# A change to a kernel

A Trainium2 kernel in Tile for eight cores. Each change is traced through the code before it is run; then its result is given, and at the end why.

## The inputs

From the reference program:

~~~python
kernel_name = 'mk_xattn_ffn_d1_seqx_r8_e41e6f'
~~~

The reference program's inputs, by name, type and shape, before any split over the cores:

~~~text
x: bfloat16 [32, 64, 256]
ctx_2048: bfloat16 [32, 64, 256]
L0_ffn_gate_kernel: bfloat16 [256, 8]
L0_ffn_w0_kernel: bfloat16 [8, 256, 512]
L0_ffn_w1_kernel: bfloat16 [8, 256, 512]
L0_ffn_wo_kernel: bfloat16 [8, 512, 256]
~~~

## The kernel

This version passes the check below.

~~~python
import numpy as np
from concourse import mybir, bass
ACT = mybir.ActivationFunctionType
ALU = mybir.AluOpType
AX = mybir.AxisListType
BF = mybir.dt.bfloat16
F32 = mybir.dt.float32
I32 = mybir.dt.int32
NE, D, M = 8, 256, 512
NT, NH, C = 2, 16, 64
NWARM = 6
SAFE = 60.0
def input_shard_spec():
    m = ("core_a", "core_b", "hbm")
    return {"x": (m, None, None), "ctx_2048": (m, None, None)}
def _consts():
    p = np.arange(128)
    ident = np.eye(128)
    tri = (p[:, None] < p[None, :]).astype(np.float32) - 256.0 * np.eye(128)
    hm = (p[:, None] // 8 == np.arange(NH)[None, :]).astype(np.float32)
    iota = np.broadcast_to(np.arange(C) - 256.0, (128, C))
    ones = np.full((128, 128), 1.0 / D)
    blk = (p[:, None] // 8 == p[None, :] // 8).astype(np.float32)
    low = np.broadcast_to(np.tril(np.ones((NE, NE)), -1).reshape(1, -1), (128, NE * NE))
    return hm, np.concatenate([ident, tri, iota, ones, blk, low], axis=1)
def kernel(tc, ins, outs):
    nc = tc.nc
    x, ctx = ins["x"], ins["ctx_2048"]
    gate, w0, w1, wo = (ins["L0_ffn_" + n + "_kernel"] for n in ("gate", "w0", "w1", "wo"))
    out = outs[0]
    import ml_dtypes
    hm_np, k_np = _consts()
    kd = nc.inline_tensor(k_np.astype(ml_dtypes.bfloat16), name="kconst")
    hd = nc.inline_tensor(hm_np.astype(np.float32), name="kheads")
    KW = k_np.shape[1]
    ENG = mybir.EngineType
    with tc.tile_pool(name="cst", bufs=1) as cst, tc.tile_pool(name="wts", bufs=1) as wts, \
            tc.tile_pool(name="act", bufs=1) as act, tc.tile_pool(name="pt", bufs=4) as ptp, \
            tc.tile_pool(name="ps", bufs=3, space=bass.MemoryType.PSUM) as ps, \
            tc.tile_pool(name="po", bufs=1, space=bass.MemoryType.PSUM) as po, \
            tc.tile_pool(name="pm", bufs=1, space=bass.MemoryType.PSUM) as pm:
        xs = act.tile([128, NT, 256], BF, name="xs")
        cs = act.tile([128, NT, 256], BF, name="cs")
        kc = cst.tile([128, KW], BF, name="kc")
        hm = cst.tile([128, NH], F32, name="hm")
        gb = wts.tile([128, 2, NE], BF, name="gb")
        xv = x[:, :, :].flatten_outer_dims().rearrange("(t p) d -> p t d", t=NT)
        cv = ctx[:, :, :].flatten_outer_dims().rearrange("(t p) d -> p t d", t=NT)
        nc.sync.dma_start(out=xs[:, 0], in_=xv[:, 0])
        nc.scalar.dma_start(out=cs[:], in_=cv)
        nc.sync.dma_start(out=hm[:], in_=hd[:, :])
        nc.sync.dma_start(out=xs[:, 1], in_=xv[:, 1])
        nc.sync.dma_start(out=kc[:], in_=kd[:, :])
        nc.sync.dma_start(out=gb[:], in_=gate[:, :].rearrange("(k p) e -> p k e", p=128))
        ident, tri = kc[:, 0:128], kc[:, 128:256]
        iota, ones, blk = kc[:, 256:256 + C], kc[:, 256 + C:384 + C], kc[:, 384 + C:512 + C]
        low = kc[:, 512 + C:512 + C + NE * NE].rearrange("p (a b) -> p a b", a=NE)
        w0s, w1s, wos = [], [], []
        wall = [wts.tile([128, NE * 1024], BF, name=f"wall{i}") for i in range(3)]
        for e in range(NE):
            a, b, c = (w[:, e * 1024:(e + 1) * 1024].rearrange("p (k m) -> p k m", k=k)
                       for w, k in zip(wall, (2, 2, 4)))
            nc.sync.dma_start(out=a, in_=w0[e].rearrange("(k p) m -> p k m", p=128))
            nc.sync.dma_start(out=b, in_=w1[e].rearrange("(k p) m -> p k m", p=128))
            nc.sync.dma_start(out=c, in_=wo[e].rearrange("(k p) d -> p k d", p=128))
            w0s.append(a), w1s.append(b), wos.append(c)
        warm = cst.tile([128, 512], BF, name="warm")
        e0 = cst.tile([128, 2], F32, name="e0")
        eps = cst.tile([128, 1], F32, name="eps")
        q = act.tile([128, NT, 256], BF, name="q")
        kma = [act.tile([128, NH * 256], BF, name=f"km{t}") for t in range(NT)]
        kms = [[kma[t][:, h * 256:(h + 1) * 256] for h in range(NH)] for t in range(NT)]
        vTa = act.tile([128, NT, 2, NH, 9], BF, name="vT")
        vT = [vTa[:, t] for t in range(NT)]
        xT = [act.tile([128, 2, 128], BF, name=f"xT{t}") for t in range(NT)]
        gh = wts.tile([128, 2, NE], BF, name="gh")
        gl = wts.tile([128, 2, NE], BF, name="gl")
        mv = [act.tile([128, 2], F32, name=f"mv{t}") for t in range(NT)]
        rs = [act.tile([128, 1], F32, name=f"rs{t}") for t in range(NT)]
        xg = [[act.tile([128, NE, C], BF, name=f"xg{t}{c}") for c in range(2)] for t in range(NT)]
        DT = [act.tile([128, 4, 128], BF, name=f"DT{t}") for t in range(NT)]
        mine = [act.tile([128, 256], BF, name=f"mine{t}") for t in range(3)]
        every = [act.tile([128, 8, 256], BF, name=f"every{t}") for t in range(3)]
        V, A, G, PE = nc.vector, nc.scalar, nc.gpsimd, nc.tensor
        def stats(src, dst, tag):
            st = act.tile([128, 6], F32, name="st" + tag)
            V.bn_stats(st[:], src)
            yield
            V.bn_aggr(dst, st[:])
        def rsqrt_steps(dst, var, tag):
            v = act.tile([128, 1], F32, name="v" + tag)
            y = act.tile([128, 1], F32, name="y" + tag)
            z = act.tile([128, 1], F32, name="z" + tag)
            a = act.tile([128, 1], F32, name="a" + tag)
            b = act.tile([128, 1], F32, name="b" + tag)
            V.tensor_scalar(v[:], var, 1e-5, 256.0, ALU.add, ALU.mult)
            yield
            V.tensor_scalar(y[:].bitcast(I32), v[:].bitcast(I32), -0.5, float(0x5F3759DF), ALU.mult, ALU.add)
            yield
            V.scalar_tensor_tensor(a[:], y[:], v[:], y[:], ALU.mult, ALU.mult)
            yield
            V.scalar_tensor_tensor(z[:], a[:], -3.0, y[:], ALU.add, ALU.mult)
            yield
            V.scalar_tensor_tensor(b[:], z[:], v[:], z[:], ALU.mult, ALU.mult)
            yield
            V.scalar_tensor_tensor(dst, b[:], -12.0, z[:], ALU.add, ALU.mult)
        def mkq(t):
            V.tensor_scalar(q[:, t], xs[:, t], mv[t][:, 0:1], rs[t][:], ALU.subtract, ALU.mult)
        def mkkm(t, h, eng=V):
            eng.tensor_scalar_mul(kms[t][h], cs[:, t, :], hm[:, h:h + 1])
        def mkT(src, tag):
            tp = (pm if tag == "m" else po).tile([128, NT, 2, 128], BF, name="tp", tag=tag)
            for t in range(NT):
                for c in range(2):
                    PE.transpose(tp[:, t, c, :], src[:, t, c * 128:(c + 1) * 128], ident)
            return tp
        def cpv(tp, t):
            V.tensor_copy(vT[t][:, :, :, 0:8], tp[:, t].rearrange("p c (h e) -> p c h e", e=8))
        def mkgate():
            gm = pm.tile([128, NE], F32, name="gm", tag="m")
            gf = wts.tile([128, 2, NE], F32, name="gf")
            for c in range(2):
                PE.matmul(gm[:], ones, gb[:, c, :], start=c == 0, stop=c == 1)
            V.tensor_tensor(gf[:], gb[:], gm[:].unsqueeze(1).broadcast_to([128, 2, NE]), ALU.subtract)
            V.tensor_copy(gh[:], gf[:])
            V.tensor_tensor(gl[:], gf[:], gh[:], ALU.subtract)
        class Chain:
            def __init__(self, t, ops):
                self.t, self.ops = t, ops
            def norm(self):
                t, ops = self.t, self.ops
                rc = act.tile([128, 2, NH], F32, name=f"rc{t}")
                on = act.tile([128, 2, NH, 8], BF, name=f"on{t}")
                V.reciprocal(rc[:], ops[:, :, :, 8])
                V.tensor_tensor(on[:], ops[:, :, :, 0:8],
                                rc[:].unsqueeze(3).broadcast_to([128, 2, NH, 8]), ALU.mult)
                self.onf = on[:].rearrange("p c h e -> p c (h e)")
            def resid(self):
                t = self.t
                tgt = pm.tile([128, 256], F32, name="xps", tag="m")
                for mc in range(2):
                    o = tgt[:, mc * 128:(mc + 1) * 128]
                    PE.matmul(o, xT[t][:, mc], ident, start=mc == 0, stop=False, skip_group_check=True)
                    PE.matmul(o, self.onf[:, mc], ident, start=False, stop=True, skip_group_check=True)
                self.x1 = tgt[:]
                if t == 0:
                    x1 = act.tile([128, 256], F32, name="x1")
                    V.tensor_copy(x1[:], tgt[:])
                    self.x1 = x1[:]
            def small(self, shape, dt, name):
                if self.t == 0:
                    return pm.tile(shape, dt, name=name, tag="m")
                return po.tile(shape, dt, name=name, tag="o")
            def logit(self):
                t = self.t
                self.lg = self.small([128, NE], F32, "lg")
                k = 0
                for src in (xT[t][:], self.onf):
                    for c in range(2):
                        for g in (gh, gl):
                            PE.matmul(self.lg[:], src[:, c, :], g[:, c, :], start=k == 0, stop=k == 7)
                            k += 1
            def top2(self):
                t = self.t
                self.L = act.tile([128, NE], F32, name=f"L{t}")
                self.mx = act.tile([128, 8], F32, name=f"mx{t}")
                self.mask = act.tile([128, NE], BF, name=f"mask{t}")
                self.mv2 = act.tile([128, 2], F32, name=f"mv2{t}")
                self.rs2 = act.tile([128, 1], F32, name=f"rs2{t}")
                sg = stats(self.x1, self.mv2[:], f"h{t}")
                next(sg)
                V.tensor_copy(self.L[:], self.lg[:])
                next(sg, None)
                V.max(self.mx[:], self.L[:])
                self.rq = rsqrt_steps(self.rs2[:], self.mv2[:, 1:2], f"h{t}")
                next(self.rq)
                V.tensor_scalar(self.mask[:], self.L[:], self.mx[:, 1:2], None, ALU.is_ge)
                next(self.rq)
            def rank(self):
                self.pp = self.small([128, NE], F32, "pp")
                PE.matmul(self.pp[:], tri, self.mask[:], start=True, stop=True)
            def onehot(self):
                t = self.t
                next(self.rq)
                self.Dm = act.tile([128, NE, C], BF, name=f"D{t}")
                V.scalar_tensor_tensor(self.Dm[:], iota.unsqueeze(1).broadcast_to([128, NE, C]), 0.0,
                                       self.pp[:].unsqueeze(2).broadcast_to([128, NE, C]),
                                       ALU.add, ALU.is_equal, accum_out=placed[:, t:t + 1])
                next(self.rq)
            def xhat(self):
                t = self.t
                next(self.rq)
                next(self.rq, None)
                self.xh = act.tile([128, 256], BF, name=f"xh{t}")
                V.tensor_scalar(self.xh[:], self.x1, self.mv2[:, 0:1], self.rs2[:], ALU.subtract, ALU.mult)
                self.dd = act.tile([128, 1], F32, name=f"dd{t}")
                V.scalar_tensor_tensor(self.dd[:], self.mx[:, 0:1], self.mx[:, 1:2], self.rs2[:],
                                       ALU.subtract, ALU.mult)
            def gather(self):
                t = self.t
                xps = []
                for c in range(2):
                    xp = ps.tile([128, NE, C], F32, name="xp", tag="s")
                    PE.matmul(xp[:].rearrange("p e s -> p (e s)"), self.xh[:, c * 128:(c + 1) * 128],
                              self.Dm[:].rearrange("p e s -> p (e s)"), start=True, stop=True)
                    if t == 0 or c == 1:
                        V.tensor_copy(xg[t][c][:], xp[:])
                    else:
                        A.copy(xg[t][c][:], xp[:])
            def weight(self):
                t = self.t
                th = act.tile([128, 1], F32, name=f"th{t}")
                A.activation(th[:], self.dd[:], ACT.Tanh, scale=0.5)
                self.th = th
            def weight2(self):
                t, th = self.t, self.th
                c2 = act.tile([128, 1], F32, name=f"c2{t}")
                cw = act.tile([128, NE], F32, name=f"cw{t}")
                G.tensor_scalar(c2[:], th[:], -0.5, 0.5, ALU.mult, ALU.add)
                G.tensor_scalar(cw[:], self.L[:], self.mx[:, 0:1], th[:], ALU.is_ge, ALU.mult)
                cwb = act.tile([128, NE], BF, name=f"cwb{t}")
                G.tensor_scalar(cwb[:], cw[:], c2[:], None, ALU.add)
                self.Dw = act.tile([128, NE, C], BF, name=f"Dw{t}")
                G.tensor_tensor(self.Dw[:], self.Dm[:], cwb[:].unsqueeze(2).broadcast_to([128, NE, C]), ALU.mult)
            def dtr(self):
                t = self.t
                pool, tag = (po, "o") if t == 0 else (pm, "m")
                dt_ = pool.tile([128, 4, 128], BF, name="dt_", tag=tag)
                for k in range(4):
                    PE.transpose(dt_[:, k], self.Dw[:, 2 * k:2 * k + 2, :].rearrange("p e s -> p (e s)"), ident)
                A.copy(DT[t][:], dt_[:])
        class Moe:
            def __init__(self, t):
                self.t = t
                self.hp, self.its = {}, {}
                self.ysb = [act.tile([128, 256], BF, name=f"ysb{t}{k}") for k in range(4)]
                self.acc = None
            def h(self, k, hs=(0, 1)):
                t = self.t
                hp = ps.tile([128, 2, 2, 2, 2, C], F32, name="hp", tag="s")
                for b in hs:
                    self.hp[k, b] = hp
                    for wi, ws in ((0, w0s), (1, w1s)):
                        for j in range(2):
                            e = 2 * k + j
                            for mm in range(2):
                                mc = 2 * b + mm
                                for c in range(2):
                                    PE.matmul(hp[:, wi, b, mm, j, :], ws[e][:, c, mc * 128:(mc + 1) * 128],
                                              xg[t][c][:, e, :], start=c == 0, stop=c == 1)
            def gs(self, k, hs=(0, 1)):
                si = ptp.tile([128, 2, 2, 2, C], BF, name="si")
                lo, hi = hs[0], hs[-1] + 1
                A.activation(si[:, lo:hi], self.hp[k, lo][:, 0, lo:hi], ACT.Silu)
                self.its[k, lo] = si
            def gm(self, k, hs=(0, 1)):
                lo, hi = hs[0], hs[-1] + 1
                it = ptp.tile([128, 2, 2, 2, C], BF, name="it")
                V.tensor_tensor(it[:, lo:hi], self.its[k, lo][:, lo:hi], self.hp[k, lo][:, 1, lo:hi], ALU.mult)
                for b in hs:
                    self.its[k, b] = it
            def g(self, k, hs=(0, 1)):
                self.gs(k, hs)
                self.gm(k, hs)
            def y(self, k, hs=(0, 1)):
                if hs[0] == 0:
                    self.yp = ps.tile([128, 256], F32, name="yp", tag="s")
                yp = self.yp[:]
                for b in hs:
                    for mm in range(2):
                        mc = 2 * b + mm
                        for j in range(2):
                            PE.matmul(yp[j * 64:(j + 1) * 64, :], self.its[k, b][:, b, mm, j, :],
                                      wos[2 * k + j][:, mc, :], start=mc == 0, stop=mc == 3)
                if hs[-1] == 1:
                    A.copy(self.ysb[k][:], yp)
            def parts(self):
                if self.t == 0:
                    return [(self.acc[0], slice(0, 128))]
                return [(self.acc[0], slice(0, 64)), (self.acc[1], slice(64, 128))]
            def base(self, onf):
                self.acc = [po.tile([128, 256], F32, name="acc", tag="o")]
                if self.t == 1:
                    self.acc.append(pm.tile([128, 256], F32, name="accb", tag="m"))
                for acc, p in self.parts():
                    PE.matmul(acc[p], ident[:, p], xs[:, self.t], start=True, stop=False, skip_group_check=True)
                for mc in range(2):
                    for acc, p in self.parts():
                        PE.matmul(acc[p, mc * 128:(mc + 1) * 128], onf[:, mc, p], ident,
                                  start=False, stop=False, skip_group_check=True)
            def s(self, k):
                for acc, p in self.parts():
                    PE.matmul(acc[p], DT[self.t][:, k, p], self.ysb[k][:], start=False, stop=k == 3,
                              skip_group_check=True)
            def fin(self):
                if self.t == 0:
                    V.tensor_copy(mine[0][:], self.acc[0][:])
                else:
                    A.copy(mine[2][64:128], self.acc[1][64:128])
                    V.tensor_copy(mine[1][0:64], self.acc[0][0:64])
        placed = act.tile([128, NT], F32, name="placed")
        ok = act.tile([128, 4], F32, name="ok")
        okp = act.tile([128, 1], BF, name="okp")
        peak = act.tile([128, 2, NT], F32, name="peak")
        bnd = act.tile([128, NT], F32, name="bnd")
        flag = act.tile([128, 1], I32, name="flag")
        def square(i, src):
            sq = act.tile([128, NT, 256], BF, name=f"sq{i}")
            V.tensor_tensor(sq[:], src[:], src[:], ALU.mult)
            return sq
        def bound(i, sq):
            nb = pm.tile([128, NT, 256], F32, name="nb", tag="m")
            PE.matmul(nb[:].rearrange("p t d -> p (t d)"), blk, sq[:].rearrange("p t d -> p (t d)"),
                      start=True, stop=True)
            V.tensor_reduce(peak[:, i], nb[:], AX.X, ALU.max)
        def verdict():
            G.tensor_tensor(bnd[:], peak[:, 0], peak[:, 1], ALU.mult)
            G.tensor_scalar(ok[:, 0:2], bnd[:], 8.0 * SAFE * SAFE, None, ALU.is_le)
            G.tensor_scalar(ok[:, 2:4], placed[:], 2.0, None, ALU.is_equal)
            G.tensor_tensor(ok[:, 0:2], ok[:, 0:2], ok[:, 2:4], ALU.mult)
            G.tensor_tensor(okp[:], ok[:, 0:1], ok[:, 1:2], ALU.mult)
        def raise_flag():
            fl = pm.tile([128, 1], F32, name="fl", tag="m")
            PE.matmul(fl[:], ones, okp[:], start=True, stop=True)
            V.tensor_scalar(flag[:], fl[:], 0.5, None, ALU.not_equal)
        def keepwarm(n):
            kw = ps.tile([128, 512], F32, name="kw", tag="s")
            for _ in range(n):
                PE.matmul(kw[:], warm[:, 0:128], warm[:], start=True, stop=True)
        def slow():
            with tc.tile_pool(name="sl", bufs=1) as sl:
                def T(shape, name, dt=F32):
                    return sl.tile(shape, dt, name="z" + name)
                sc = 8.0 ** -0.5
                o_all = T([128, NT, 2, NH * 9], "o")
                smx = T([128, 2 * NT], "mx")
                pr = T([128, 2 * NT, 2, 128], "pr", BF)
                pT = T([128, 2 * NT, 2, 128], "pT", BF)
                s_ps = ps.tile([128, 2 * NT, 256], F32, name="s_ps", tag="s")
                t_ps = ps.tile([128, 2 * NT, 2, 128], BF, name="t_ps", tag="s")
                a_ps = ps.tile([128, 2 * NT, 9], F32, name="a_ps", tag="s")
                with tc.For_i(0, NH, 1) as h:
                    for i in range(2 * NT):
                        t, mc = divmod(i, 2)
                        PE.matmul(s_ps[:, i], q[:, t, mc * 128:(mc + 1) * 128], kma[t][:, bass.ds(h * 256, 256)],
                                  start=True, stop=True)
                    V.tensor_reduce(smx[:], s_ps[:], AX.X, ALU.max)
                    V.tensor_scalar(smx[:], smx[:], -sc, None, ALU.mult)
                    for i in range(2 * NT):
                        A.activation(pr[:, i].rearrange("p c n -> p (c n)"), s_ps[:, i], ACT.Exp,
                                     bias=smx[:, i:i + 1], scale=sc)
                    for i in range(2 * NT):
                        for c in range(2):
                            PE.transpose(t_ps[:, i, c], pr[:, i, c], ident)
                    V.tensor_copy(pT[:], t_ps[:])
                    for i in range(2 * NT):
                        for c in range(2):
                            vv = vT[i // 2][:, c].rearrange("p h e -> p (h e)")
                            PE.matmul(a_ps[:, i], pT[:, i, c], vv[:, bass.ds(h * 9, 9)], start=c == 0, stop=c == 1)
                    V.tensor_copy(o_all[:].rearrange("p t m f -> p (t m) f")[:, :, bass.ds(h * 9, 9)], a_ps[:])
                rc = T([128, 2 * NT, NH], "rc")
                on = T([128, 2 * NT, NH, 8], "on", BF)
                ov_ = o_all[:].rearrange("p t m (h e) -> p (t m) h e", e=9)
                V.reciprocal(rc[:], ov_[:, :, :, 8])
                V.tensor_tensor(on[:], ov_[:, :, :, 0:8],
                                rc[:].unsqueeze(3).broadcast_to([128, 2 * NT, NH, 8]), ALU.mult)
                onf = on[:].rearrange("p (t c) h e -> p t c (h e)", c=2)
                x_ps = ps.tile([128, NT, 256], F32, name="x_ps", tag="s")
                l_ps = ps.tile([128, NT, NE], F32, name="l_ps", tag="s")
                for t in range(NT):
                    for mc in range(2):
                        o = x_ps[:, t, mc * 128:(mc + 1) * 128]
                        PE.matmul(o, xT[t][:, mc], ident, start=True, stop=False)
                        PE.matmul(o, onf[:, t, mc], ident, start=False, stop=True)
                    k = 0
                    for src in (xT[t][:], onf[:, t]):
                        for c in range(2):
                            for g in (gh, gl):
                                PE.matmul(l_ps[:, t], src[:, c, :], g[:, c, :], start=k == 0, stop=k == 7)
                                k += 1
                xx = T([128, NT, 256], "xx")
                L = T([128, NT, NE], "L")
                V.tensor_copy(xx[:], x_ps[:])
                V.tensor_copy(L[:], l_ps[:])
                smv, srs = T([128, NT, 2], "mv"), T([128, NT], "rs")
                xh = T([128, NT, 256], "xh", BF)
                for t in range(NT):
                    for _ in stats(xx[:, t], smv[:, t], f"z{t}"):
                        pass
                    for _ in rsqrt_steps(srs[:, t:t + 1], smv[:, t, 1:2], f"z{t}"):
                        pass
                    V.tensor_scalar(xh[:, t], xx[:, t], smv[:, t, 0:1], srs[:, t:t + 1], ALU.subtract, ALU.mult)
                gt, eq = T([128, NE, NE], "gt"), T([128, NE, NE], "eq")
                rank = T([128, NT, NE], "rk")
                for t in range(NT):
                    other = L[:, t].unsqueeze(1).broadcast_to([128, NE, NE])
                    this = L[:, t].unsqueeze(2).broadcast_to([128, NE, NE])
                    V.tensor_tensor(gt[:], other, this, ALU.is_gt)
                    V.tensor_tensor(eq[:], other, this, ALU.is_equal)
                    V.tensor_tensor(eq[:], eq[:], low, ALU.mult)
                    V.tensor_tensor(gt[:], gt[:], eq[:], ALU.add)
                    V.tensor_reduce(rank[:, t], gt[:], AX.X, ALU.add)
                sel = [T([128, NT, NE], f"sel{r}") for r in range(2)]
                val = [T([128, NT], f"val{r}") for r in range(2)]
                tmp = T([128, NT, NE], "tmp")
                for r in range(2):
                    V.tensor_scalar(sel[r][:], rank[:], float(r), None, ALU.is_equal)
                    V.tensor_tensor(tmp[:], sel[r][:], L[:], ALU.mult)
                    V.tensor_reduce(val[r][:], tmp[:], AX.X, ALU.add)
                dd, cw = T([128, NT], "dd"), T([128, NT, NE], "cw")
                V.tensor_tensor(dd[:], val[0][:], val[1][:], ALU.subtract)
                V.tensor_tensor(dd[:], dd[:], srs[:], ALU.mult)
                A.activation(dd[:], dd[:], ACT.Tanh, scale=0.5)
                V.tensor_scalar(val[0][:], dd[:], 0.5, 0.5, ALU.mult, ALU.add)
                V.tensor_scalar(val[1][:], dd[:], -0.5, 0.5, ALU.mult, ALU.add)
                for r in range(2):
                    V.tensor_tensor(sel[r][:], sel[r][:], val[r][:].unsqueeze(2).broadcast_to([128, NT, NE]), ALU.mult)
                V.tensor_tensor(cw[:], sel[0][:], sel[1][:], ALU.add)
                xh_ps = ps.tile([128, 2, NT, 128], BF, name="xh_ps", tag="s")
                for t in range(NT):
                    for c in range(2):
                        PE.transpose(xh_ps[:, c, t], xh[:, t, c * 128:(c + 1) * 128], ident)
                xhT = T([128, 2, 256], "xT", BF)
                V.tensor_copy(xhT[:], xh_ps[:].rearrange("p c t k -> p c (t k)"))
                hp = [ps.tile([128, 2, 2, 256], F32, name=f"shp{b}", tag="s") for b in range(2)]
                y_ps = ps.tile([128, NT, 256], F32, name="y_ps", tag="s")
                si, it = T([128, 2, 256], "si", BF), T([128, 4, 256], "it", BF)
                with tc.For_i(0, NE, 1) as e:
                    for b in range(2):
                        for wi in range(2):
                            for mm in range(2):
                                for c in range(2):
                                    off = c * M + (2 * b + mm) * 128
                                    PE.matmul(hp[b][:, wi, mm], wall[wi][:, bass.ds(e * 1024 + off, 128)], xhT[:, c],
                                              start=c == 0, stop=c == 1)
                        A.activation(si[:], hp[b][:, 0], ACT.Silu)
                        V.tensor_tensor(it[:, 2 * b:2 * b + 2], si[:], hp[b][:, 1], ALU.mult)
                    for t in range(NT):
                        for mc in range(4):
                            PE.matmul(y_ps[:, t], it[:, mc, t * 128:(t + 1) * 128],
                                      wall[2][:, bass.ds(e * 1024 + mc * D, D)], start=mc == 0, stop=mc == 3)
                    for t in range(NT):
                        V.scalar_tensor_tensor(xx[:, t], y_ps[:, t], cw[:, t, bass.ds(e, 1)], xx[:, t],
                                               ALU.mult, ALU.add)
                V.tensor_copy(mine[0][:], xx[:, 0])
                V.tensor_copy(xs[:, 1], xx[:, 1])
                for z in (ch1.onf, xg[1][0][:], xg[1][1][:], DT[1][:], m1.ysb[0][:], m1.its[1, 0][:]):
                    G.memset(z, 0.0)
        ops_t, pts = {}, {}
        def S(i):
            t, g = divmod(i, 8)
            sp = ps.tile([128, 2, 2, 256], F32, name="sp", tag="s")
            for j in range(2):
                h = 2 * g + j
                for c in range(2):
                    PE.matmul(sp[:, j, c, :], kms[t][h][:, c * 128:(c + 1) * 128], q[:, t, :],
                              start=True, stop=True)
            pt = ptp.tile([128, 2, 2, 256], BF, name="pt")
            A.activation(pt[:], sp[:], ACT.Exp, scale=8.0 ** -0.5)
            pts[i] = pt
        def AV(i):
            t, g = divmod(i, 8)
            if g == 0:
                ops_t[t] = po.tile([128, 2, NH, 9], F32, name="ops", tag="o")
            for j in range(2):
                h = 2 * g + j
                for mc in range(2):
                    for c in range(2):
                        PE.matmul(ops_t[t][:, mc, h, :], pts[i][:, j, c, mc * 128:(mc + 1) * 128],
                                  vT[t][:, c, h, :], start=c == 0, stop=c == 1)
        with tc.collective(replica_groups=[list(range(8))], shared_outs=[e[:] for e in every], sems=3) as cc:
            with tc.manual_schedule(engines={ENG.PE, ENG.Activation, ENG.DVE}):
                V.memset(warm[:], 0.0)
                V.memset(e0[:], 1.0)
                V.memset(eps[:], 1e-5)
                G.memset(vTa[:], 1.0)
                A.activation(e0[:, 0:1], e0[:, 1:2], ACT.Sqrt)
                wp = pm.tile([128, 512], F32, name="wp", tag="m")
                for i in range(NWARM):
                    PE.matmul(wp[:], warm[:, 0:128], warm[:], start=True, stop=True)
                s0 = stats(xs[:, 0], mv[0][:], "q0")
                next(s0), next(s0, None)
                A.activation(rs[0][:], mv[0][:, 1:2], ACT.Sqrt, bias=eps[:])
                A.activation(e0[:, 0:1], e0[:, 1:2], ACT.Exp)
                tv = mkT(cs, "m")
                tx = mkT(xs, "o")
                mkkm(0, 0)
                V.reciprocal(rs[0][:], rs[0][:])
                mkkm(0, 1)
                mkq(0)
                s1 = stats(xs[:, 1], mv[1][:], "q1")
                mkkm(0, 2), mkkm(0, 3)
                cpv(tv, 0)
                for h in range(8, 16):
                    mkkm(1, h, G)
                S(0)
                S(1)
                V.tensor_copy(xT[0][:], tx[:, 0])
                V.tensor_copy(xT[1][:], tx[:, 1])
                next(s1)
                mkkm(0, 4)
                next(s1, None)
                mkkm(0, 5)
                cpv(tv, 1)
                r1 = rsqrt_steps(rs[1][:], mv[1][:, 1:2], "q1")
                for h in range(6, 16):
                    mkkm(0, h)
                    next(r1, None)
                mkq(1)
                sk = square(0, cs)
                sq = square(1, q)
                for i in range(2, 5):
                    S(i)
                    AV(i - 2)
                mkgate()
                for h in range(4):
                    mkkm(1, h)
                S(5)
                AV(3)
                bound(0, sk)
                for h in range(4, 8):
                    mkkm(1, h)
                S(6)
                AV(4)
                S(7)
                AV(5)
                bound(1, sq)
                for i in range(8, 10):
                    S(i)
                    AV(i - 2)
                ch0 = Chain(0, ops_t[0])
                m0, m1 = Moe(0), Moe(1)
                ch0.norm()
                S(10)
                AV(8)
                ch0.resid()
                S(11)
                AV(9)
                ch0.logit()
                ch0.top2()
                S(12)
                AV(10)
                ch0.rank()
                ch0.onehot()
                ch0.xhat()
                S(13)
                AV(11)
                S(14)
                AV(12)
                ch0.weight()
                ch0.weight2()
                S(15)
                AV(13)
                ch0.gather()
                AV(14)
                A.activation(e0[:, 0:1], e0[:, 1:2], ACT.Silu)
                keepwarm(3)
                AV(15)
                ch1 = Chain(1, ops_t[1])
                ch1.norm()
                m0.h(0)
                ch1.resid()
                ch1.logit()
                m0.gs(0)
                m0.h(1)
                ch1.top2()
                m0.gm(0)
                ch1.rank()
                m0.gs(1)
                m0.h(2)
                ch1.onehot()
                m0.gm(1)
                m0.y(0)
                m0.y(1)
                m0.gs(2)
                ch1.xhat()
                verdict()
                ch0.dtr()
                m0.h(3)
                m0.gm(2)
                ch1.gather()
                m0.gs(3)
                m0.base(ch0.onf)
                m0.s(0)
                m0.s(1)
                m0.y(2)
                m0.gm(3)
                ch1.weight()
                ch1.weight2()
                m1.h(0)
                m1.g(0)
                m1.h(1)
                raise_flag()
                m0.y(3)
                m1.y(0)
                m0.s(2)
                m1.g(1)
                ch1.dtr()
                m0.s(3)
                m0.fin()
                bad = nc.values_load(flag[0:1, 0:1])
                with tc.If(bad != 0, preferred_fallthrough_block=False):
                    slow()
                m1.h(2)
                m1.base(ch1.onf)
                m1.s(0)
                m1.g(2)
                m1.y(1)
                m1.h(3, [0])
                m1.g(3, [0])
                m1.h(3, [1])
                m1.g(3, [1])
                m1.s(1)
                m1.y(2)
                m1.y(3, [0])
                m1.y(3, [1])
                m1.s(2)
                m1.s(3)
                m1.fin()
            ov = out[:, :, :].flatten_outer_dims().rearrange("(r t p) d -> p t r d", t=NT, p=128)
            parts = ((0, slice(0, 128)), (1, slice(0, 64)), (1, slice(64, 128)))
            for i, (t, p) in enumerate(parts):
                cc.remote_dma_broadcast_einops(every[i][p], mine[i][p], remote_sem=cc.sems[i],
                                               repeat="R P F -> S P R F")
            for i, (t, p) in enumerate(parts):
                cc.wait_inc(cc.sems[i], 16, acquire=[every[i][p]])
                (nc.scalar if i == 2 else nc.sync).dma_start(out=ov[p, t], in_=every[i][p])
~~~

## The check

Each version is built for the chip and then run in the instruction-level simulator with its race detector on. The run must end, and the outputs must be finite and agree with the reference within bounds. A version can fail by a data race, a semaphore race, a deadlock, NaN or inf, wrong values, a read of memory that it has not written, or a refusal by the build. The simulator fills memory that was never written with NaN and refuses most reads of bytes that still belong to an earlier tile. Tile gives a tile its slot at its first write; tiles of one tag take their slots in the order in which the code first writes them, while other ready work may be reordered; a deadlock over slots is found when the kernel is built. The race detector takes semaphore waits and drains, with what follows from them, as order. Queue order serves between TensorE's matmuls and transposes, except in the row-tile case below; on another engine it does not order a compute instruction's write after an earlier compute instruction's read, whatever the distance. It also counts as data races, when nothing orders them, two engines on one PSUM bank and 32-partition quadrant, reads included; two matmuls from different row tiles of one tiling mode into one bank and quadrant; and two Pool instructions in which different Q7 cores both read or both write the same 16 partitions, the cores being counted from each operand's start partition. A wait on an engine's compute instruction covers its earlier compute instructions. Most reads of SBUF or PSUM bytes last written under another tensor's name are refused, padding included.

## Change 1, to the kernel above

~~~diff
--- before.py
+++ after.py
@@ -294,7 +294,7 @@
                               skip_group_check=True)
             def fin(self):
                 if self.t == 0:
-                    V.tensor_copy(mine[0][:], self.acc[0][:])
+                    A.copy(mine[0][:], self.acc[0][:])
                 else:
                     A.copy(mine[2][64:128], self.acc[1][64:128])
                     V.tensor_copy(mine[1][0:64], self.acc[0][0:64])
@@ -337,8 +337,9 @@
                 pr = T([128, 2 * NT, 2, 128], "pr", BF)
                 pT = T([128, 2 * NT, 2, 128], "pT", BF)
                 s_ps = ps.tile([128, 2 * NT, 256], F32, name="s_ps", tag="s")
-                t_ps = ps.tile([128, 2 * NT, 2, 128], BF, name="t_ps", tag="s")
-                a_ps = ps.tile([128, 2 * NT, 9], F32, name="a_ps", tag="s")
+                u_ps = ps.tile([128, 2, 512], F32, name="u_ps", tag="s")
+                t_ps = u_ps[:, 0].bitcast(BF).rearrange("p (i c n) -> p i c n", i=2 * NT, c=2)
+                a_ps = u_ps[:, 1, 0:18 * NT].rearrange("p (i f) -> p i f", f=9)
                 with tc.For_i(0, NH, 1) as h:
                     for i in range(2 * NT):
                         t, mc = divmod(i, 2)
@@ -352,12 +353,12 @@
                     for i in range(2 * NT):
                         for c in range(2):
                             PE.transpose(t_ps[:, i, c], pr[:, i, c], ident)
-                    V.tensor_copy(pT[:], t_ps[:])
+                    V.tensor_copy(pT[:], t_ps)
                     for i in range(2 * NT):
                         for c in range(2):
                             vv = vT[i // 2][:, c].rearrange("p h e -> p (h e)")
                             PE.matmul(a_ps[:, i], pT[:, i, c], vv[:, bass.ds(h * 9, 9)], start=c == 0, stop=c == 1)
-                    V.tensor_copy(o_all[:].rearrange("p t m f -> p (t m) f")[:, :, bass.ds(h * 9, 9)], a_ps[:])
+                    V.tensor_copy(o_all[:].rearrange("p t m f -> p (t m) f")[:, :, bass.ds(h * 9, 9)], a_ps)
                 rc = T([128, 2 * NT, NH], "rc")
                 on = T([128, 2 * NT, NH, 8], "on", BF)
                 ov_ = o_all[:].rearrange("p t m (h e) -> p (t m) h e", e=9)
@@ -422,7 +423,7 @@
                         PE.transpose(xh_ps[:, c, t], xh[:, t, c * 128:(c + 1) * 128], ident)
                 xhT = T([128, 2, 256], "xT", BF)
                 V.tensor_copy(xhT[:], xh_ps[:].rearrange("p c t k -> p c (t k)"))
-                hp = [ps.tile([128, 2, 2, 256], F32, name=f"shp{b}", tag="s") for b in range(2)]
+                hp = [ps.tile([128, 2, 2, 256], F32, name="shp", tag="s")] * 2
                 y_ps = ps.tile([128, NT, 256], F32, name="y_ps", tag="s")
                 si, it = T([128, 2, 256], "si", BF), T([128, 4, 256], "it", BF)
                 with tc.For_i(0, NE, 1) as e:
@@ -442,10 +443,12 @@
                     for t in range(NT):
                         V.scalar_tensor_tensor(xx[:, t], y_ps[:, t], cw[:, t, bass.ds(e, 1)], xx[:, t],
                                                ALU.mult, ALU.add)
+                A.activation(e0[:, 0:1], e0[:, 1:2], ACT.Silu)
                 V.tensor_copy(mine[0][:], xx[:, 0])
                 V.tensor_copy(xs[:, 1], xx[:, 1])
                 for z in (ch1.onf, xg[1][0][:], xg[1][1][:], DT[1][:], m1.ysb[0][:], m1.its[1, 0][:]):
                     G.memset(z, 0.0)
+                V.memset(m1.hp[2, 0][:], 0.0)
         ops_t, pts = {}, {}
         def S(i):
             t, g = divmod(i, 8)
@@ -594,14 +597,14 @@
                 m0.y(3)
                 m1.y(0)
                 m0.s(2)
+                m0.s(3)
                 m1.g(1)
+                m0.fin()
                 ch1.dtr()
-                m0.s(3)
-                m0.fin()
+                m1.h(2)
                 bad = nc.values_load(flag[0:1, 0:1])
                 with tc.If(bad != 0, preferred_fallthrough_block=False):
                     slow()
-                m1.h(2)
                 m1.base(ch1.onf)
                 m1.s(0)
                 m1.g(2)
~~~

### Trace

1. Diff, in order.
 - `fin` for t=0: the copy of `acc[0]` (PSUM, `po` tag "o") into `mine[0]` moves from VectorE to ScalarE.
 - `slow`: `t_ps` and `a_ps` (two tiles of `ps` tag "s") become views of one tile `u_ps` [128,2,512] F32, and two copies read the views directly.
 - `slow`: the two `shp` tiles become one tile listed twice.
 - `slow`: a Silu on `e0` is added, and `V.memset(m1.hp[2, 0][:], 0.0)` after the Pool memsets.
 - Main stream: `m0.s(3)` moves up before `m1.g(1)`, `m0.fin()` moves before `ch1.dtr()`, and `m1.h(2)` moves ahead of `values_load` and the `If`.

2. `fin`. ScalarE may read fp32 PSUM and write bf16 SBUF. `acc[0]` is written by `m0.base` and `m0.s(0..3)`, all earlier in program order. Its slot is next claimed by `m1.base`, after the `If`. `mine[0]` gains a cross-engine write order, ScalarE outside and VectorE inside the branch. Can the broadcast miss one of the writes? `DT[1]` already has that form, written by `A.copy` outside, by `G.memset` inside, read by PE later, and Tile derives the semaphores from tile accesses. The waits are made for the new pair likewise.

3. `u_ps` shapes. 2·512·4 = 4096 bytes, two banks, the same as `sp`. `u_ps[:, 0]` is 512 fp32 = 2048 bytes = 1024 bf16, and i·c·n = 4·2·128 = 1024. `u_ps[:, 1, 0:36]` splits into 4·9. Transposes therefore stay in the first bank and the AV matmuls in the second. The Trainium skill says a 2-byte transpose clears its own bank's bits; the AV sums lie in the other bank, so none is lost. Each transpose writes 128 contiguous elements on a 4-byte start, so each element lands at its own address. The output dtype still equals the input's, bf16.

4. Trips of the first loop. At h=0 the 8 transposes fill 2048 bytes, the copy into `pT` reads all 1024 elements, and 4 groups of two matmuls fill 36 columns, each closed before the next `start`. h=8 does the same at column 72. h=15 writes `o_all` columns 135..143. Reads come after writes of the same tile under the same name, and the back edge is a full barrier. No read of another tensor's bytes appears.

5. One `shp` tile. At e=0, b=0: matmuls write wi=0 (bank 0) and wi=1 (bank 1), Silu reads wi=0, the product reads wi=1. At b=1 PE overwrites the same tile. Could the overwrite come early? It is a write after reads of one tile, which Tile tracks, so PE waits for ScalarE and VectorE. `it[:, 2:4]` is separate from `it[:, 0:2]`. e=4 and e=7 repeat this. Within a bank mm=0 is complete before mm=1 starts, so clearing bits harms nothing.

6. Slots. Tag "s" has 3 slots of two banks, and `po` and `pm` one bank each: 8 banks. Before the `If`, the late first writes are `m1.h(0)`, `m1.h(1)`, the `yp` of `m0.y(3)`, the `yp` of `m1.y(0)`, `m1.h(2)`. The two `yp` tiles are freed by ScalarE copies and h(1) by `m1.g(1)`, all emitted before `m1.h(2)`. So `m1.h(2)` waits only for earlier work.

7. Inside the branch `m1.hp[2]` keeps one slot, because its reader `m1.g(2)` comes after. Two remain. First loop: `s_ps` and `u_ps`, two. Then `x_ps` and `l_ps`, two, both read by copies. Then `xh_ps`, one, read by the copy into `xhT`. Then `shp` and `y_ps`, two. The old three-at-once demand would have exceeded two; the merged tiles fit exactly. After the branch, `g(2)` precedes `y(1)` and `h(3)`. No slot cycle.

8. PE order after the moves: `m0.y(3)`, `m1.y(0)`, `m0.s(2)`, `m0.s(3)`, transposes of `ch1.dtr`, `m1.h(2)`. `m0.s(3)` needs `ysb[3]`, copied on ScalarE right after `y(3)`. ScalarE order: copy `ysb[3]`, copy `m1.ysb[0]`, Silu of `g(1)`, `fin` copy, `DT[1]` copy. The `fin` copy waits for `s(3)`, which waits on a copy earlier in that queue. No cycle. `ch1.dtr` claims "m" after the flag is read from `fl`, as before.

9. The memset. `m1.hp[2, 0]` exists by then, since `m1.h(2)` now runs first. VectorE writing fp32 to PSUM is legal. The value read later is zero on the slow path, which removes garbage computed from the fast path; `its[1,0]`, `xg`, `ysb[0]` and `DT[1]` are zeroed as before. On the fast path the PE result stands. The Pool memsets of `xg[1]` now follow PE reads in `m1.h(2)`, a cross-engine order that Tile makes.

10. Does that memset fit an access pattern? `hp` has five free dims, 2·2·2·2·64 = 1024 contiguous fp32 in 4096 bytes, and the Trainium skill names a 4-D tensor layout for an operand. Existing engine operands reach at most four free dims, as `vTa[:]` does. The dims are wholly contiguous and merge into one run of 1024; whether the builder merges them is not shown. This stays a residual risk of refusal, not a shown fault. The bf16 view of an fp32 tile is a similar unshown builder point.

11. The added Silu reads `e0[:, 1:2]`, set by the early memset, and writes column 0, which has no consumer. It leaves the Silu table active at the branch's end.

12. Weighing: orders, slots, banks and values all close on the printed lines. The riskiest new access is `m1.hp[2]` held live across the branch; it closes because `u_ps` and the shared `shp` bring the branch to two slots, and the `memset` clears it before `m1.g(2)`. The one open doubt is a build refusal over the five-free-dim memset or the narrowing bitcast. The forecast is a pass.

Verdict before the run: it passes the check (chance of passing: 80 in 100).

### Result

The version passed the check.

## Why change 1 passed

A near version deadlocked:

~~~text
concourse.bass_interp.DeadlockException: Deadlock detected!
Tile s_ps_1022 (needed by I-1025, BassTileLoopBlock from kernel.py::342) is waiting for a slot of tag 's' of pool 'ps' (bufs=3); only 1 of that tag's slots is held (by hp_974), but this control-flow block can't start until as many are free as its body uses.
If the tiles on a line above must be live at the same time, raise bufs= for their tag or give some of them another tag.
Core 0 deadlocked waiting for tile slot s_ps_1022 (space=PSUM, bytes=524288, tag=Some("s_ps_107")) in instruction I-1025
[cut]
~~~

From that version to this one:

~~~diff
--- before.py
+++ after.py
@@ -338,6 +338,7 @@
                 pT = T([128, 2 * NT, 2, 128], "pT", BF)
                 s_ps = ps.tile([128, 2 * NT, 256], F32, name="s_ps", tag="s")
-                t_ps = ps.tile([128, 2 * NT, 2, 128], BF, name="t_ps", tag="s")
-                a_ps = ps.tile([128, 2 * NT, 9], F32, name="a_ps", tag="s")
+                u_ps = ps.tile([128, 2, 512], F32, name="u_ps", tag="s")
+                t_ps = u_ps[:, 0].bitcast(BF).rearrange("p (i c n) -> p i c n", i=2 * NT, c=2)
+                a_ps = u_ps[:, 1, 0:18 * NT].rearrange("p (i f) -> p i f", f=9)
                 with tc.For_i(0, NH, 1) as h:
                     for i in range(2 * NT):
@@ -353,10 +354,10 @@
                         for c in range(2):
                             PE.transpose(t_ps[:, i, c], pr[:, i, c], ident)
-                    V.tensor_copy(pT[:], t_ps[:])
+                    V.tensor_copy(pT[:], t_ps)
                     for i in range(2 * NT):
                         for c in range(2):
                             vv = vT[i // 2][:, c].rearrange("p h e -> p (h e)")
                             PE.matmul(a_ps[:, i], pT[:, i, c], vv[:, bass.ds(h * 9, 9)], start=c == 0, stop=c == 1)
-                    V.tensor_copy(o_all[:].rearrange("p t m f -> p (t m) f")[:, :, bass.ds(h * 9, 9)], a_ps[:])
+                    V.tensor_copy(o_all[:].rearrange("p t m f -> p (t m) f")[:, :, bass.ds(h * 9, 9)], a_ps)
                 rc = T([128, 2 * NT, NH], "rc")
                 on = T([128, 2 * NT, NH, 8], "on", BF)
@@ -423,5 +424,5 @@
                 xhT = T([128, 2, 256], "xT", BF)
                 V.tensor_copy(xhT[:], xh_ps[:].rearrange("p c t k -> p c (t k)"))
-                hp = [ps.tile([128, 2, 2, 256], F32, name=f"shp{b}", tag="s") for b in range(2)]
+                hp = [ps.tile([128, 2, 2, 256], F32, name="shp", tag="s")] * 2
                 y_ps = ps.tile([128, NT, 256], F32, name="y_ps", tag="s")
                 si, it = T([128, 2, 256], "si", BF), T([128, 4, 256], "it", BF)
~~~

Moving `m1.h(2)` ahead of the `If` keeps its `hp` tile live across the branch, because `m1.g(2)` reads it afterwards. Tag "s" has `bufs=3`, so `slow()` is left with two slots. That is where the change could most easily have broken.

The near version kept `s_ps`, `t_ps` and `a_ps` as three tiles used in one `For_i`. Its message says the loop block "can't start until as many are free as its body uses", with one slot held by `hp_974`: three needed, two free. The rule comes from the message.

In this version `u_ps = ps.tile([128, 2, 512], F32, ...)` carries both views, so the first loop uses two tiles. The second loop had `shp0`, `shp1` and `y_ps`; with `[ps.tile(..., name="shp", tag="s")] * 2` it also uses two. The message names only the first loop; that the second alone would have stopped the build is likely, not run.

The merge keeps values right. `t_ps` fills the first 2 KiB bank and `a_ps` lies in the second, so transposes, which clear their bank's bits by the PSUM page, do not touch the AV sums. In the kernel before the change `m1.h(2)` stood after the `If`, so all three slots could be free.

On a chip. No chip run of this version is shown, and a pass in the simulator leaves that open.

The trace in hindsight. Step 7 decided it: one slot held, two left, each stage of `slow()` needing at most two. Step 9 is right that the Pool memsets of `xg[1]` now follow the PE reads in `m1.h(2)`, but that kind of order is not new: `m1.h(0)` and `m1.h(1)` already read `xg[1]` before the branch, so PE reads preceded those memsets in the earlier kernel too. The pass settles step 10's two doubts: the build accepts the memset over `hp` with five free dims and the bf16 view of `u_ps`. Both rested on unprinted builder behaviour, as the step said.

To carry over. When a tile is made live across an `If` or loop block, count its tag's remaining slots against the tiles each block inside uses. When tiles are merged to fit, check that transposes and accumulating matmuls stay in separate PSUM banks.
